# A change to a kernel

A Trainium2 kernel in Tile for eight cores. Each change is traced through the code before it is run; then its result is given, and at the end why.

## The inputs

From the reference program:

~~~python
kernel_name = 'mk_hybrid_d1_jaxref_r8_1381dd'
~~~

The reference program's inputs, by name, type and shape, before any split over the cores:

~~~text
L0_attn_a_x: bfloat16 [8, 512, 128]
L0_attn_a_attn_circuit_params: bfloat16 [16, 8]
L0_attn_a_ffn_circuit_params: bfloat16 [16]
L0_attn_a_w1: bfloat16 [512, 16]
L0_attn_a_b1: bfloat16 [512]
L0_attn_a_w2: bfloat16 [128, 512]
L0_attn_a_b2: bfloat16 [128]
L0_attn_a_gamma1: bfloat16 [128]
L0_attn_a_beta1: bfloat16 [128]
L0_attn_a_gamma2: bfloat16 [128]
L0_attn_a_beta2: bfloat16 [128]
L0_attn_b_wq: bfloat16 [128, 128]
L0_attn_b_wk: bfloat16 [128, 128]
L0_attn_b_wv: bfloat16 [128, 128]
L0_attn_b_wo: bfloat16 [128, 128]
L0_attn_b_rf: bfloat16 [32, 8]
L0_ffn_Wr: bfloat16 [8, 128]
L0_ffn_W1: bfloat16 [8, 128, 512]
L0_ffn_W2: bfloat16 [8, 512, 128]
~~~

## The kernel

This version passes the check below. Parts that the changes do not touch are left out, as marked.

~~~python
import math
import concourse.bass as bass
import concourse.tile as tile
from concourse import mybir
from concourse.kernels.custom_comms.mesh import tile_mesh_allgather_device
F32 = mybir.dt.float32
BF16 = mybir.dt.bfloat16
F16 = mybir.dt.float16
U32 = mybir.dt.uint32
ALU = mybir.AluOpType
ACT = mybir.ActivationFunctionType
AX = mybir.AxisListType
GROUPS = [list(range(8))]
MAGIC = 12582912.0
PI = math.pi
TWO_PI = 2.0 * math.pi
EPS = 1e-5
SIN_2PI = 6.283184
HALF_PI = 1.570796
def input_shard_spec():
    return {"L0_attn_a_x": (("core_a", "core_b", "hbm"), None, None)}
def kernel(tc, ins, outs):
# ... lines 23 to 31 left out
    ):
        def T(shape, dt, name):
            return cst.tile(shape, dt, name=name)
        def bank(tag, name, dt=F32):
            return ps.tile([128, 512 if dt == F32 else 1024], dt, tag=tag, name=name, bufs={"u": 3, "d": 3, "k": 2}[tag])
# ... lines 37 to 46 left out
        def bcast(name):
            t = T([128, 128], BF16, name)
            nc.sync.dma_start(out=t[:], in_=ins[pa + name][:].unsqueeze(0).to_broadcast([128, 128]))
            return t
# ... lines 51 to 73 left out
        nid = T([128, 128], F16, "nid")
        cneg = T([128, 128], BF16, "cneg")
# ... lines 76 to 81 left out
        q0 = [T([128, 2, 17], F32, f"q0{h}") for h in range(2)]
        q1 = [T([128, 2, 17], F32, f"q1{h}") for h in range(2)]
# ... lines 84 to 93 left out
        bm8b = T([128, 16], BF16, "bm8b")
# ... lines 95 to 99 left out
        def consts_route():
            g.iota(iota8[:], pattern=[[1, 8]], base=0, channel_multiplier=0, allow_small_or_imprecise_dtypes=True)
            g.affine_select(out=sut[:], in_=ones[:], compare_op=ALU.is_gt, fill=0.0, base=0, pattern=[[1, 128]], channel_multiplier=-1)
            g.affine_select(out=sui[:], in_=ones[:], compare_op=ALU.is_ge, fill=0.0, base=0, pattern=[[1, 128]], channel_multiplier=-1)
            yield
            g.iota(thr[:], pattern=[[1024, 9]], base=0, channel_multiplier=0, allow_small_or_imprecise_dtypes=True)
            g.memset(ones64[:], 1.0)
            yield
# ... lines 108 to 152 left out
        wT = T([128, 4, 128], BF16, "wT")
        Wp = [T([128, 512], BF16, f"Wp{i}") for i in range(2)]
# ... lines 155 to 191 left out
        def ln(xin, o, tag, mul=1.0):
            mv, rs = yield from ln_stats(xin, tag, mul)
            for t in range(2):
                v.tensor_scalar(out=o[:, t], in0=xin[:, t], scalar1=mv[:, t, 0:1], scalar2=rs[:, t:t + 1], op0=ALU.subtract, op1=ALU.mult)
        def frac(u, o, n, tag):
            t1 = T([128, 2, n], F32, "ca" + tag)
            v.tensor_scalar(out=t1[:], in0=u, scalar1=0.25, scalar2=MAGIC, op0=ALU.add, op1=ALU.add)
            v.scalar_tensor_tensor(out=o, in0=t1[:], scalar=MAGIC, in1=u, op0=ALU.subtract, op1=ALU.subtract)
        def transpose2(src, h, name):
            p = bank("d", "pt" + name, BF16)
            for t in range(2):
                pe.transpose(p[:, t * 128:(t + 1) * 128], src[:, t], ident[:])
            yield
            o = T([128, 256], BF16, "xT" + name)
            v.tensor_copy(o[:], p[:, 0:256])
            return o
        def stage_a(h):
            u = T([128, 2, 128], F32, f"u{h}")
            yield from ln(x[h], u, f"0{h}", TWO_PI * TWO_PI)
            aa = T([128, 2, 128], F32, f"aa{h}")
            frac(u[:], aa[:], 128, f"a{h}")
            aag = aa[:].rearrange("p t (h k) -> p (t h) k", k=8)
            s.activation(d0[h][:, :, 1:8], aag[:, :, 1:8], ACT.Sin, bias=halfpi[:], scale=-SIN_2PI)
            s.activation(d1[h][:, :, 0:1], aag[:, :, 0:1], ACT.Sin, bias=halfpi[:], scale=-SIN_2PI)
            yield
            ao = T([128, 2, 128], F32, f"ao{h}")
            v.tensor_tensor_scan(ao[:].rearrange("p a b -> p (a b)"), d0[h][:].rearrange("p a b -> p (a b)"),
                                 d1[h][:].rearrange("p a b -> p (a b)"), 0.0, op0=ALU.mult, op1=ALU.add)
            z = T([128, 2, 128], F32, f"z{h}")
            v.scalar_tensor_tensor(out=z[:], in0=u[:], scalar=TWO_PI, in1=ao[:], op0=ALU.mult, op1=ALU.add)
            mv, rs = yield from ln_stats(z, f"1{h}")
            uq = T([128, 2, 16], F32, f"uq{h}")
            for t in range(2):
                v.scalar_tensor_tensor(out=uq[:, t], in0=z[:, t, 0:16], scalar=mv[:, t, 0:1], in1=g1q[:], op0=ALU.subtract, op1=ALU.mult)
            for t in range(2):
                v.scalar_tensor_tensor(out=uq[:, t], in0=uq[:, t], scalar=rs[:, t:t + 1], in1=be1q[:], op0=ALU.mult, op1=ALU.add)
            qa = T([128, 2, 16], F32, f"qa{h}")
            frac(uq[:], qa[:], 16, f"q{h}")
            s.activation(q0[h][:, :, 1:16], qa[:, :, 1:16], ACT.Sin, bias=halfpi[:], scale=-SIN_2PI)
            s.activation(q1[h][:, :, 0:1], qa[:, :, 0:1], ACT.Sin, bias=halfpi[:], scale=-SIN_2PI)
            nmr = T([128, 2], F32, f"nmr{h}")
            v.scalar_tensor_tensor(out=nmr[:], in0=mv[:, :, 0], scalar=-1.0, in1=rs[:], op0=ALU.mult, op1=ALU.mult)
            yield
            qq = T([128, 2, 17], BF16, f"qq{h}")
            v.tensor_tensor_scan(qq[:].rearrange("p a b -> p (a b)"), q0[h][:].rearrange("p a b -> p (a b)"),
                                 q1[h][:].rearrange("p a b -> p (a b)"), 0.0, op0=ALU.mult, op1=ALU.add)
            pq = bank("d", f"pq{h}", BF16)
            for t in range(2):
                pe.transpose(pq[0:17, t * 128:(t + 1) * 128], qq[:, t], ident[:])
# ... lines 241 to 243 left out
            for t in range(2):
                s.activation(x1n[:, t], z[:, t], ACT.Identity, bias=nmr[:, t:t + 1], scale=rs[:, t:t + 1])
            x1 = T([128, 2, 128], F32, f"x1{h}")
            g.tensor_tensor(out=x1[:], in0=x1n[:], in1=g1[:].unsqueeze(1).to_broadcast([128, 2, 128]), op=ALU.mult)
            yield
            ph = [bank("u", f"ph{h}{k}") for k in range(2)]
            for j in range(4):
                pe.matmul(ph[j // 2][:, j % 2 * 256:j % 2 * 256 + 256], w1T[:, j], qT[:], start=True, stop=True)
            g.tensor_tensor(out=x1[:], in0=x1[:], in1=be1b[:].unsqueeze(1).to_broadcast([128, 2, 128]), op=ALU.add)
            hT = T([128, 4, 256], BF16, f"hT{h}")
            for k in range(2):
                s.activation(hT[:, 2 * k:2 * k + 2].rearrange("p a b -> p (a b)"), ph[k][:], ACT.Relu)
            yield
            pf = bank("d", f"pf{h}")
            for j in range(4):
                for t in range(2):
                    pe.matmul(pf[:, t * 128:(t + 1) * 128], hT[:, j, t * 128:(t + 1) * 128], w2T[:, j], start=j + t == 0, stop=j == 3, skip_group_check=True)
            y2 = T([128, 2, 128], F32, f"y2{h}")
            v.tensor_add(y2[:], x1[:], pf[:, 0:256].rearrange("p (a b) -> p a b", a=2))
            xa = T([128, 2, 128], F32, f"xa{h}")
            mv, rs = yield from ln_stats(y2, f"2{h}")
            for t in range(2):
                v.scalar_tensor_tensor(out=xa[:, t], in0=y2[:, t], scalar=mv[:, t, 0:1], in1=g2[:], op0=ALU.subtract, op1=ALU.mult)
            for t in range(2):
                v.scalar_tensor_tensor(out=xa[:, t], in0=xa[:, t], scalar=rs[:, t:t + 1], in1=bx[h][:, t], op0=ALU.mult, op1=ALU.add)
            return xa
        class Moe:
            pass
        def moe_begin(tag):
            m = Moe()
            m.tag = tag
            m.xT = [None, None]
            m.mx = T([128, 4, 8], F32, "mx" + tag)
            m.mi = T([128, 4, 8], U32, "mi" + tag)
            m.oh = T([128, 4, 2, 8], F32, "oh" + tag)
            m.cnt = T([128, 4, 8], BF16, "cnt" + tag)
            m.wc = None
            m.hs = {}
            m.units = [(h, e) for h in range(2) for e in range(8)]
            m.nup = m.ndown = 0
            m.pend = []
            return m
        def moe_front(m, h, xin):
            tag = f"{m.tag}{h}"
            xm = T([128, 2, 128], BF16, "xm" + tag)
            yield from ln(xin, xm, "m" + tag)
            yield
            m.xT[h] = yield from transpose2(xm, h, "m" + tag)
            pl = bank("d", "pl" + tag)
            for t in range(2):
                pe.matmul(pl[:, t * 8:(t + 1) * 8], m.xT[h][:, t * 128:(t + 1) * 128], wrT[:], start=True, stop=True)
            yield
            sl = slice(2 * h, 2 * h + 2)
            lg = T([128, 2, 8], F32, "lg" + tag)
            v.tensor_copy(lg[:].rearrange("p a b -> p (a b)"), pl[:, 0:16])
            for t in range(2):
                v.max(m.mx[:, 2 * h + t], lg[:, t])
            for t in range(2):
                v.max_index(m.mi[:, 2 * h + t], m.mx[:, 2 * h + t], lg[:, t])
            v.tensor_tensor(out=m.oh[:, sl], in0=iota8[:].unsqueeze(1).unsqueeze(1).to_broadcast([128, 2, 2, 8]),
                            in1=m.mi[:, sl, 0:2].unsqueeze(3).to_broadcast([128, 2, 2, 8]), op=ALU.is_equal)
            v.tensor_tensor(out=m.cnt[:, sl], in0=m.oh[:, sl, 0], in1=m.oh[:, sl, 1], op=ALU.add)
            yield
        def moe_route(m):
            tag = m.tag
            pc = bank("d", "pc" + tag)
            for t in range(4):
                pe.matmul(pc[:, 0:8], ones[:], m.cnt[:, t], start=t == 0, stop=t == 3)
            mine = T([128, 8], F32, "mine" + tag)
            v.tensor_copy(mine[:], pc[:, 0:8])
            every = T([128, 8, 8], F32, "every" + tag)
            tile_mesh_allgather_device(tc, every[:], mine[:], "R p f -> S p R f", replica_groups=GROUPS)
            yield
            pp = bank("d", "pp" + tag)
            ppv = pp[:, 0:32].rearrange("p (a b) -> p a b", a=4)
            mm = [(3, 0, 4, sut)]
            for t1 in range(3):
                mm.append((t1, 0, t1 + 1, sut))
                mm.append((t1, t1 + 1, 4, sui))
            for i, (t1, lo, hi, mat) in enumerate(mm):
                pe.matmul(ppv[:, lo:hi], mat[:], m.cnt[:, t1:t1 + 1].to_broadcast([128, hi - lo, 8]), start=i == 0, stop=i == len(mm) - 1, skip_group_check=True)
            dl = T([128, 4], F32, "dl" + tag)
            v.tensor_sub(dl[:], m.mx[:, :, 0], m.mx[:, :, 1])
            th = T([128, 4], F32, "th" + tag)
            s.activation(th[:], dl[:], ACT.Tanh, scale=0.5)
            w = T([128, 4, 2], F32, "w" + tag)
            g.tensor_scalar(out=w[:, :, 0], in0=th[:], scalar1=0.5, scalar2=0.5, op0=ALU.mult, op1=ALU.add)
            g.tensor_scalar(out=w[:, :, 1], in0=th[:], scalar1=-0.5, scalar2=0.5, op0=ALU.mult, op1=ALU.add)
            yield
            cx = T([128, 72], F32, "cx" + tag)
            ev = T([128, 8, 8], F32, "ev" + tag)
            v.memset(cx[:, 0:1], 0.0)
            v.tensor_copy(ev[:], every[:].rearrange("p r e -> p e r"))
            v.tensor_tensor_scan(cx[:, 1:65], ones64[:], ev[:].rearrange("p e r -> p (e r)"), 0.0, op0=ALU.mult, op1=ALU.add)
            base = cx[:].rearrange("p (e r) -> p e r", r=8)[:, 0:8, bass.ds(pid, 1)].rearrange("p e r -> p r e")
            pos = T([128, 4, 8], F32, "pos" + tag)
            v.tensor_tensor(out=pos[:], in0=ppv, in1=base.to_broadcast([128, 4, 8]), op=ALU.add)
            pm = T([128, 4, 2, 8], F32, "pm" + tag)
            v.tensor_tensor(out=pm[:], in0=m.oh[:], in1=pos[:].unsqueeze(2).to_broadcast([128, 4, 2, 8]), op=ALU.mult)
            pk = T([128, 4, 2], F32, "pk" + tag)
            v.tensor_reduce(pk[:], pm[:], axis=AX.X, op=ALU.add)
            ge = T([128, 8, 9], F32, "ge" + tag)
            v.tensor_tensor(out=ge[:], in0=pk[:].rearrange("p a b -> p (a b)").unsqueeze(2).to_broadcast([128, 8, 9]),
                            in1=thr[:].unsqueeze(1).to_broadcast([128, 8, 9]), op=ALU.is_ge)
            dd = T([128, 8, 8], F32, "dd" + tag)
            v.tensor_sub(dd[:], ge[:, :, 0:8], ge[:, :, 1:9])
            v.tensor_mul(dd[:], dd[:], w[:].rearrange("p a b -> p (a b)").unsqueeze(2).to_broadcast([128, 8, 8]))
            wc = T([128, 4, 8], F32, "wc" + tag)
            ddv = dd[:].rearrange("p (a k) e -> p a k e", k=2)
            v.tensor_add(wc[:], ddv[:, :, 0], ddv[:, :, 1])
            m.wc = wc
            yield
        def up(m):
            i = m.nup
            m.nup += 1
            h, e = m.units[i]
            w1v = W1[:, e].rearrange("d (p j) -> d p j", j=4)
            ht = hbp.tile([128, 4, 256], BF16, tag="h", name=f"h{e}{h}" + m.tag)
            for k in range(2):
                ph = bank("u", f"pe{e}{h}{k}" + m.tag)
                for j in range(2):
                    pe.matmul(ph[:, j * 256:(j + 1) * 256], w1v[:, :, 2 * k + j], m.xT[h][:], start=True, stop=True)
                s.activation(ht[:, 2 * k:2 * k + 2].rearrange("p a b -> p (a b)"), ph[:], ACT.Gelu)
            m.hs[i] = ht
        def down(m, tag="d", ts=(0, 1)):
# ... lines 369 to 371 left out
            if ts[0] == 0:
                po = bank(tag, f"po{e}{h}" + m.tag)
            else:
                po = bank(tag, f"po{e}{h}x" + m.tag)
            for t in ts:
                for j in range(4):
                    pe.matmul(po[:, t * 128:(t + 1) * 128], ht[:, j, t * 128:(t + 1) * 128], W2[:, e, j], start=j == 0, stop=j == 3)
            m.pend.append((i, po, ts))
            m.ndown += 1
        def combine(m, xa, res=None):
            i, po, ts = m.pend.pop(0)
            h, e = m.units[i]
            for t in ts:
                o = xa[h][:, t]
                if res is not None and e == 7:
                    o = res[h][:, t]
                v.scalar_tensor_tensor(out=o, in0=po[:, t * 128:(t + 1) * 128], scalar=m.wc[:, 2 * h + t, e:e + 1], in1=xa[h][:, t], op0=ALU.mult, op1=ALU.add)
        vv = [None, None]
        kf = [None, None]
        qf = [None, None]
        sc = [None, None]
        xTb = [None, None]
        def round_sub(pu, k, t1):
            v.tensor_scalar(out=t1[:, k * 512:(k + 1) * 512], in0=pu[k][:], scalar1=MAGIC, scalar2=MAGIC, op0=ALU.add, op1=ALU.subtract)
        def features(pu, o, tag):
            t1 = T([128, 1024], F16, "f1" + tag)
            for k in range(2):
                round_sub(pu, k, t1)
            yield
            for k in range(2):
                pe.matmul(pu[k][:], nid[:], t1[:, k * 512:(k + 1) * 512], start=False, stop=True, skip_group_check=True)
            yield
            sh = T([128, 1024], BF16, "sh" + tag)
            for k in range(2):
                c = slice(k * 512, (k + 1) * 512)
                s.activation(sh[:, c], pu[k][:], ACT.Sin, scale=PI)
                s.activation(o[:, 1, c], pu[k][:], ACT.Sin, scale=SIN_2PI)
                v.tensor_mul(o[:, 0, c], sh[:, c], sh[:, c])
            yield
        def b_norms(h, xa):
            tag = f"b{h}"
            xb = T([128, 2, 128], BF16, "xb" + tag)
            yield from ln(xa, xb, tag)
            yield
            xT = yield from transpose2(xb, h, tag)
            xTb[h] = xT
            yield
        def b_scales(h):
            tag = f"b{h}"
            xT = xTb[h]
            pqk = bank("d", "pqk" + tag)
            for i in range(2):
                pe.matmul(pqk[:, i * 256:(i + 1) * 256], wT[:, i], xT[:], start=True, stop=True)
            yield
            sq = T([128, 2, 256], F16, "sq" + tag)
            s.activation(sq[:].rearrange("p a b -> p (a b)"), pqk[:], ACT.Square)
            yield
            pn = bank("d", "pnn" + tag)
            for t in range(2):
                for i in range(2):
                    o = (t * 2 + i) * 16
                    pe.matmul(pn[:, o:o + 16], sq[:, i, t * 128:(t + 1) * 128], bm8b[:], start=True, stop=True)
                pe.matmul(pn[:, 128 + t * 128:256 + t * 128], xT[:, t * 128:(t + 1) * 128], wT[:, 2], start=True, stop=True)
            yield
            th = T([128, 64], F32, "bth" + tag)
            s.activation(th[:], pn[:, 0:64], ACT.Tanh, scale=1.0 / 32.0)
            a = T([128, 64], F32, "bea" + tag)
            b = T([128, 64], F32, "beb" + tag)
            e = g if h else v
            e.tensor_scalar(out=b[:], in0=th[:], scalar1=1.0, scalar2=None, op0=ALU.add)
            e.tensor_scalar(out=a[:], in0=th[:], scalar1=-1.0, scalar2=1.0, op0=ALU.mult, op1=ALU.add)
            v.reciprocal(b[:], b[:])
            t = T([128, 2, 2, 16], F32, "sc" + tag)
            tf = t[:].rearrange("p t i h -> p (t i h)")
            e.tensor_tensor(out=a[:], in0=a[:], in1=b[:], op=ALU.mult)
            if h:
                yield
                for k in range(3):
                    g.tensor_tensor(out=tf if k == 2 else a[:], in0=a[:], in1=a[:], op=ALU.mult)
            else:
                yield
                for k in range(3):
                    s.activation(tf if k == 2 else a[:], a[:], ACT.Square)
            iq = T([128, 2, 16], F32, "iq" + tag)
            g.tensor_scalar(out=iq[:], in0=t[:, :, 0], scalar1=1e6, scalar2=1e-30, op0=ALU.mult, op1=ALU.max)
            v.reciprocal(iq[:], iq[:])
            iqs[h] = iq
            vv[h] = T([128, 2, 16, 8], F32, "vv" + tag)
            v.tensor_copy(vv[h][:].rearrange("p t h d -> p (t h d)"), pn[:, 128:384])
            sc[h] = t
            yield
        def b_keys(h):
            xT = xTb[h]
            pu = [bank("u" if h else "k", f"puk{h}{t}") for t in range(2)]
            for t in range(2):
                pe.matmul(pu[t][:], xT[:, t * 128:(t + 1) * 128], Wp[1][:], start=True, stop=True, skip_group_check=True)
            yield
            kf[h] = T([128, 2, 1024], BF16, f"kf{h}")
            yield from features(pu, kf[h], f"k{h}")
        def b_queries(h):
            xT = xTb[h]
            pu = [bank("u", f"puq{h}{k}") for k in range(2)]
            for gg in range(4):
                pe.matmul(pu[gg // 2][:, gg % 2 * 256:gg % 2 * 256 + 256], Wp[0][:, gg * 128:(gg + 1) * 128], xT[:], start=gg % 2 == 0, stop=True, skip_group_check=True)
            yield
            qf[h] = T([128, 2, 1024], BF16, f"qf{h}")
            yield from features(pu, qf[h], f"q{h}")
        vp = [None, None]
        iqs = [None, None]
        def b_vp(h):
            t = T([128, 2, 16, 9], BF16, f"vp{h}")
            v.tensor_tensor(out=t[:, :, :, 0:8], in0=vv[h][:], in1=sc[h][:, :, 1].unsqueeze(3).to_broadcast([128, 2, 16, 8]), op=ALU.mult)
            v.tensor_copy(t[:, :, :, 8], sc[h][:, :, 1])
            vp[h] = t
        kv = T([128, 2, 4, 4, 9], BF16, "kv")
        pkv = [None]
        def b_kv_half(h):
            if h == 0:
                pkv[0] = bank("k", "pkv")
            p = pkv[0]
            for t in range(2):
                for c in range(2):
                    for gg in range(4):
                        o = (c * 4 + gg) * 36
                        rhs = vp[h][:, t, gg * 4:(gg + 1) * 4].rearrange("p a b -> p (a b)")
                        pe.matmul(p[:, o:o + 36], kf[h][:, c, t * 512 + gg * 128:t * 512 + (gg + 1) * 128], rhs,
                                  start=h + t + c + gg == 0, stop=h + t == 2, skip_group_check=True)
                pe.matmul(p[:, 0:144], cneg[:], vp[h][:, t].rearrange("p a b -> p (a b)"), start=False, stop=False, skip_group_check=True)
        def b_kv():
            for c in range(2):
                v.tensor_tensor(out=kv[:, c], in0=pkv[0][:, c * 144:(c + 1) * 144].rearrange("p (a h e) -> p a h e", a=4, h=4),
                                in1=kvm[:, c].unsqueeze(1).unsqueeze(3).to_broadcast([128, 4, 4, 9]), op=ALU.mult)
        def b_out(h, xa):
            pn = bank("d", f"pnum{h}")
            for t in range(2):
                pe.matmul(pn[:, t * 144:(t + 1) * 144], cneg[:], kv[:, 0].rearrange("p g a b -> p (g a b)"), start=t == 0, stop=False, skip_group_check=True)
                for gg in range(4):
                    o = pn[:, t * 144 + gg * 36:t * 144 + (gg + 1) * 36]
                    sl = slice(gg * 256 + t * 128, gg * 256 + (t + 1) * 128)
                    kc = kv[:, 0, gg].rearrange("p a b -> p (a b)")
                    ks = kv[:, 1, gg].rearrange("p a b -> p (a b)")
                    pe.matmul(o, qf[h][:, 0, sl], kc, start=False, stop=False, skip_group_check=True)
                    pe.matmul(o, qf[h][:, 1, sl], ks, start=False, stop=True, skip_group_check=True)
            yield
            pv = pn[:, 0:288].rearrange("p (t h e) -> p t h e", t=2, h=16)
            z = T([128, 2, 16], F32, f"zz{h}")
            v.tensor_tensor(out=z[:], in0=pv[:, :, :, 8], in1=iqs[h][:], op=ALU.max)
            v.reciprocal(z[:], z[:])
            att = T([128, 2, 16, 8], BF16, f"att{h}")
            v.tensor_tensor(out=att[:], in0=pv[:, :, :, 0:8], in1=z[:].unsqueeze(3).to_broadcast([128, 2, 16, 8]), op=ALU.mult)
            yield
            aT = yield from transpose2(att[:].rearrange("p t h d -> p t (h d)"), h, f"o{h}")
            po = bank("d", f"po_att{h}")
            for t in range(2):
                pe.matmul(po[:, t * 128:(t + 1) * 128], aT[:, t * 128:(t + 1) * 128], wT[:, 3], start=True, stop=True)
            yield
            v.tensor_add(xa[:], xa[:], po[:, 0:256].rearrange("p (a b) -> p a b", a=2))
        def step(gen, n=1):
            for _ in range(n):
                if next(gen, "end") == "end":
                    return False
            return True
        def drain(gen):
            while step(gen):
                pass
        def alternate(*gens):
            gens = list(gens)
            while gens:
                gens = [q for q in gens if step(q)]
        xa = [None, None]
        m1 = moe_begin("a")
        m2 = moe_begin("b")
        res = [T([128, 2, 128], BF16, f"res{h}") for h in range(2)]
        ov = out.rearrange("r (p t) d -> p r t d", p=128)
        def finish(h, ts):
            n = len(ts)
            allr = T([128, 8, n * 128], BF16, f"allr{h}{ts[0]}")
            tile_mesh_allgather_device(tc, allr[:], res[h][:, ts[0]:ts[0] + n].rearrange("p a b -> p (a b)"), "R p f -> S p R f",
                                       replica_groups=GROUPS, stream=f"out{h}{ts[0]}")
            nc.sync.dma_start(out=ov[:, :, 2 * h + ts[0]:2 * h + ts[0] + n], in_=allr[:].rearrange("p r (t d) -> p r t d", t=n))
        def chain_a(h):
            xa[h] = yield from stage_a(h)
            yield
            yield from moe_front(m1, h, xa[h])
        def chain_b(h):
            yield from b_out(h, xa[h])
            yield
            yield from moe_front(m2, h, xa[h])
        def lead(gen, n=1):
            with tc.high_priority(offset=LEAD):
                return step(gen, n)
        nwarm = [0]
        def warm(n, cols=512):
            nwarm[0] += 1
            p = bank("u", f"warm{nwarm[0]}")
            for _ in range(n):
                pe.matmul(p[:, 0:cols], ident[:], ones[:].unsqueeze(1).to_broadcast([128, cols // 128, 128]), start=True, stop=True)
        def moe_start(m, c0, c1, ahead):
            while m.xT[0] is None:
                lead(c0)
            up(m)
            lead(c0)
            for _ in range(ahead):
                up(m)
            while m.xT[1] is None:
                step(c1)
            while lead(c0):
                pass
            up(m)
            drain(c1)
            r = moe_route(m)
            with tc.high_priority(offset=LEAD):
                step(r)
                up(m)
                step(r)
            up(m)
            down(m, "k")
            up(m)
            down(m, "k")
            up(m)
            down(m)
            while m.nup < 9:
                up(m)
            lead(r, 99)
        def moe_pair(m, res=None):
            if m.nup < 16:
                up(m)
            if m.pend:
                combine(m, xa, res)
            while m.ndown < m.nup and (m.nup - m.ndown > LAG or m.nup == 16):
                down(m)
                combine(m, xa, res)
                if m.nup == 16:
                    break
            if m.ndown >= 8:
                while m.pend:
                    combine(m, xa, res)
        LEAD = 80
        LAG = 5
        with tc.manual_schedule(engines={pe.engine, s.engine}):
            c0, c1, pr = chain_a(0), chain_a(1), prep_a()
            lead(c0)
            step(pr)
            for i in range(4):
                lead(c0)
                step(c1)
                step(pr, 3)
                if i == 2:
                    drain(pr)
                    pb_gen = prep_b()
                    step(pb_gen, 5)
            lead(c0)
            step(c1)
            lead(c0)
            step(c1)
            drain(pb_gen)
            warm(4)
            lead(c0)
            step(c1)
            warm(5)
            lead(c0)
            step(c1)
            while m1.xT[0] is None:
                lead(c0)
                warm(1)
            moe_start(m1, c0, c1, 3)
            while m1.ndown < 8:
                moe_pair(m1)
            n0 = b_norms(0, xa[0])
            step(n0)
            moe_pair(m1)
            step(n0)
            moe_pair(m1)
            moe_pair(m1)
            step(n0)
            moe_pair(m1)
            drain(n0)
            while m1.ndown < 16:
                moe_pair(m1)
            n1 = b_norms(1, xa[1])
            lead(n1)
            k0, c0, q0 = b_keys(0), b_scales(0), b_queries(0)
            s.preload_act_table_set("silu_and_others")
            step(k0)
            step(k0)
            step(c0)
            step(k0)
            step(c0)
            step(q0)
            step(k0)
            step(q0)
            step(c0)
            step(q0)
            step(c0)
            drain(q0)
            lead(n1)
            warm(5)
            lead(n1)
            warm(1)
            lead(n1)
            k1, c1, q1 = b_keys(1), b_scales(1), b_queries(1)
            lead(n1)
            lead(c1)
            lead(k1)
            lead(k1)
            lead(c1)
            lead(c1)
            drain(c0)
            b_vp(0)
            b_kv_half(0)
            lead(k1)
            lead(c1)
            lead(k1)
            step(q1)
            step(q1)
            lead(c1, 9)
            with tc.high_priority(offset=LEAD):
                b_vp(1)
            lead(k1)
            step(q1)
            warm(2)
            b_kv_half(1)
            with tc.high_priority(offset=LEAD):
                b_kv()
            drain(q1)
            c0, c1 = chain_b(0), chain_b(1)
            lead(c0)
            lead(c0)
            step(c1)
            warm(1)
            lead(c0)
            warm(1)
            lead(c0)
            step(c1)
            step(c1)
            warm(1)
            step(c1)
            warm(8)
            lead(c0)
            step(c1)
            lead(c0)
            warm(1)
            moe_start(m2, c0, c1, 2)
            while m2.ndown < 8:
                moe_pair(m2, res)
            while m2.pend:
                combine(m2, xa, res)
            finish(0, (0, 1))
            while m2.nup < 16:
                moe_pair(m2, res)
            first = m2.ndown
            for t in range(2):
                m2.ndown = first
                while m2.ndown < 16:
                    down(m2, ts=(t,))
                    combine(m2, xa, res)
                finish(1, (t,))
~~~

## The check

Each version is built for the chip and then run in the instruction-level simulator with its race detector on. The run must end, and the outputs must be finite and agree with the reference within bounds. A version can fail by a data race, a semaphore race, a deadlock, NaN or inf, wrong values, a read of memory that it has not written, or a refusal by the build. The simulator fills memory that was never written with NaN and refuses most reads of bytes that still belong to an earlier tile. Tile gives a tile its slot at its first write; tiles of one tag take their slots in the order in which the code first writes them, while other ready work may be reordered; a deadlock over slots is found when the kernel is built.

## Change 1, to the kernel above

~~~diff
--- before.py
+++ after.py
@@ -386,122 +386,103 @@
                 if res is not None and e == 7:
                     o = res[h][:, t]
                 v.scalar_tensor_tensor(out=o, in0=po[:, t * 128:(t + 1) * 128], scalar=m.wc[:, 2 * h + t, e:e + 1], in1=xa[h][:, t], op0=ALU.mult, op1=ALU.add)
-        vv = [None, None]
-        kf = [None, None]
-        qf = [None, None]
-        sc = [None, None]
         xTb = [None, None]
-        def round_sub(pu, k, t1):
-            v.tensor_scalar(out=t1[:, k * 512:(k + 1) * 512], in0=pu[k][:], scalar1=MAGIC, scalar2=MAGIC, op0=ALU.add, op1=ALU.subtract)
-        def features(pu, o, tag):
-            t1 = T([128, 1024], F16, "f1" + tag)
-            for k in range(2):
-                round_sub(pu, k, t1)
-            yield
-            for k in range(2):
-                pe.matmul(pu[k][:], nid[:], t1[:, k * 512:(k + 1) * 512], start=False, stop=True, skip_group_check=True)
-            yield
-            sh = T([128, 1024], BF16, "sh" + tag)
-            for k in range(2):
-                c = slice(k * 512, (k + 1) * 512)
-                s.activation(sh[:, c], pu[k][:], ACT.Sin, scale=PI)
-                s.activation(o[:, 1, c], pu[k][:], ACT.Sin, scale=SIN_2PI)
-                v.tensor_mul(o[:, 0, c], sh[:, c], sh[:, c])
-            yield
         def b_norms(h, xa):
             tag = f"b{h}"
             xb = T([128, 2, 128], BF16, "xb" + tag)
             yield from ln(xa, xb, tag)
             yield
-            xT = yield from transpose2(xb, h, tag)
-            xTb[h] = xT
-            yield
-        def b_scales(h):
-            tag = f"b{h}"
-            xT = xTb[h]
-            pqk = bank("d", "pqk" + tag)
-            for i in range(2):
-                pe.matmul(pqk[:, i * 256:(i + 1) * 256], wT[:, i], xT[:], start=True, stop=True)
-            yield
-            sq = T([128, 2, 256], F16, "sq" + tag)
-            s.activation(sq[:].rearrange("p a b -> p (a b)"), pqk[:], ACT.Square)
-            yield
-            pn = bank("d", "pnn" + tag)
-            for t in range(2):
+            xTb[h] = yield from transpose2(xb, h, tag)
+        class Feat:
+            def __init__(self, h, keys):
+                self.h, self.keys = h, keys
+                self.tag = f"{'k' if keys else 'q'}{h}"
+                self.o = T([128, 2, 1024], BF16, "fo" + self.tag)
+                self.t1 = T([128, 1024], F16, "f1" + self.tag)
+                self.sh = T([128, 1024], BF16, "sh" + self.tag)
+            def mm(self, k):
+                xT = xTb[self.h]
+                if k == 0:
+                    self.pu = []
+                self.pu.append(bank("k" if self.keys and (self.h == 0 or k == 1) else "u", f"pu{self.tag}{k}"))
+                if self.keys:
+                    pe.matmul(self.pu[k][:], xT[:, k * 128:(k + 1) * 128], Wp[1][:], start=True, stop=True, skip_group_check=True)
+                else:
+                    for j in range(2):
+                        gg = 2 * k + j
+                        pe.matmul(self.pu[k][:, j * 256:(j + 1) * 256], Wp[0][:, gg * 128:(gg + 1) * 128], xT[:], start=j == 0, stop=True, skip_group_check=True)
+            def rnd(self, k):
+                v.tensor_scalar(out=self.t1[:, k * 512:(k + 1) * 512], in0=self.pu[k][:], scalar1=MAGIC, scalar2=MAGIC, op0=ALU.add, op1=ALU.subtract)
+            def sub(self, k):
+                pe.matmul(self.pu[k][:], nid[:], self.t1[:, k * 512:(k + 1) * 512], start=False, stop=True, skip_group_check=True)
+            def sins(self):
+                for k in range(2):
+                    s.activation(self.sh[:, k * 512:(k + 1) * 512], self.pu[k][:], ACT.Sin, scale=PI)
+                for k in range(2):
+                    s.activation(self.o[:, 1, k * 512:(k + 1) * 512], self.pu[k][:], ACT.Sin, scale=SIN_2PI)
+            def sq(self, k, e):
+                c = slice(k * 512, (k + 1) * 512)
+                e.tensor_tensor(out=self.o[:, 0, c], in0=self.sh[:, c], in1=self.sh[:, c], op=ALU.mult)
+        class Scale:
+            def __init__(self, h):
+                self.h = h
+                self.tag = f"b{h}"
+                self.vp = T([128, 2, 16, 9], BF16, f"vp{h}")
+                self.t = T([128, 2, 2, 16], F32, f"sc{h}")
+                self.iq = T([128, 2, 16], F32, f"iq{h}")
+            def mm_qk(self):
+                self.pqk = bank("d", "pqk" + self.tag)
                 for i in range(2):
-                    o = (t * 2 + i) * 16
-                    pe.matmul(pn[:, o:o + 16], sq[:, i, t * 128:(t + 1) * 128], bm8b[:], start=True, stop=True)
-                pe.matmul(pn[:, 128 + t * 128:256 + t * 128], xT[:, t * 128:(t + 1) * 128], wT[:, 2], start=True, stop=True)
-            yield
-            th = T([128, 64], F32, "bth" + tag)
-            s.activation(th[:], pn[:, 0:64], ACT.Tanh, scale=1.0 / 32.0)
-            a = T([128, 64], F32, "bea" + tag)
-            b = T([128, 64], F32, "beb" + tag)
-            e = g if h else v
-            e.tensor_scalar(out=b[:], in0=th[:], scalar1=1.0, scalar2=None, op0=ALU.add)
-            e.tensor_scalar(out=a[:], in0=th[:], scalar1=-1.0, scalar2=1.0, op0=ALU.mult, op1=ALU.add)
-            v.reciprocal(b[:], b[:])
-            t = T([128, 2, 2, 16], F32, "sc" + tag)
-            tf = t[:].rearrange("p t i h -> p (t i h)")
-            e.tensor_tensor(out=a[:], in0=a[:], in1=b[:], op=ALU.mult)
-            if h:
-                yield
+                    pe.matmul(self.pqk[:, i * 256:(i + 1) * 256], wT[:, i], xTb[self.h][:], start=True, stop=True)
+            def square(self):
+                self.sq = T([128, 2, 256], F16, "sq" + self.tag)
+                s.activation(self.sq[:].rearrange("p a b -> p (a b)"), self.pqk[:], ACT.Square)
+            def mm_n(self):
+                self.pn = pn = bank("d", "pnn" + self.tag)
+                for t in range(2):
+                    for i in range(2):
+                        o = (t * 2 + i) * 16
+                        pe.matmul(pn[:, o:o + 16], self.sq[:, i, t * 128:(t + 1) * 128], bm8b[:], start=True, stop=True)
+                    pe.matmul(pn[:, 128 + t * 128:256 + t * 128], xTb[self.h][:, t * 128:(t + 1) * 128], wT[:, 2], start=True, stop=True)
+            def tanh(self):
+                self.th = T([128, 64], F32, "bth" + self.tag)
+                s.activation(self.th[:], self.pn[:, 0:64], ACT.Tanh, scale=1.0 / 32.0)
+            def ratio(self):
+                self.a = T([128, 64], F32, "bea" + self.tag)
+                b = T([128, 64], F32, "beb" + self.tag)
+                v.tensor_scalar(out=b[:], in0=self.th[:], scalar1=1.0, scalar2=None, op0=ALU.add)
+                v.tensor_scalar(out=self.a[:], in0=self.th[:], scalar1=-1.0, scalar2=1.0, op0=ALU.mult, op1=ALU.add)
+                v.reciprocal(b[:], b[:])
+                v.tensor_tensor(out=self.a[:], in0=self.a[:], in1=b[:], op=ALU.mult)
+            def power(self):
                 for k in range(3):
-                    g.tensor_tensor(out=tf if k == 2 else a[:], in0=a[:], in1=a[:], op=ALU.mult)
-            else:
-                yield
-                for k in range(3):
-                    s.activation(tf if k == 2 else a[:], a[:], ACT.Square)
-            iq = T([128, 2, 16], F32, "iq" + tag)
-            g.tensor_scalar(out=iq[:], in0=t[:, :, 0], scalar1=1e6, scalar2=1e-30, op0=ALU.mult, op1=ALU.max)
-            v.reciprocal(iq[:], iq[:])
-            iqs[h] = iq
-            vv[h] = T([128, 2, 16, 8], F32, "vv" + tag)
-            v.tensor_copy(vv[h][:].rearrange("p t h d -> p (t h d)"), pn[:, 128:384])
-            sc[h] = t
-            yield
-        def b_keys(h):
-            xT = xTb[h]
-            pu = [bank("u" if h else "k", f"puk{h}{t}") for t in range(2)]
-            for t in range(2):
-                pe.matmul(pu[t][:], xT[:, t * 128:(t + 1) * 128], Wp[1][:], start=True, stop=True, skip_group_check=True)
-            yield
-            kf[h] = T([128, 2, 1024], BF16, f"kf{h}")
-            yield from features(pu, kf[h], f"k{h}")
-        def b_queries(h):
-            xT = xTb[h]
-            pu = [bank("u", f"puq{h}{k}") for k in range(2)]
-            for gg in range(4):
-                pe.matmul(pu[gg // 2][:, gg % 2 * 256:gg % 2 * 256 + 256], Wp[0][:, gg * 128:(gg + 1) * 128], xT[:], start=gg % 2 == 0, stop=True, skip_group_check=True)
-            yield
-            qf[h] = T([128, 2, 1024], BF16, f"qf{h}")
-            yield from features(pu, qf[h], f"q{h}")
-        vp = [None, None]
-        iqs = [None, None]
-        def b_vp(h):
-            t = T([128, 2, 16, 9], BF16, f"vp{h}")
-            v.tensor_tensor(out=t[:, :, :, 0:8], in0=vv[h][:], in1=sc[h][:, :, 1].unsqueeze(3).to_broadcast([128, 2, 16, 8]), op=ALU.mult)
-            v.tensor_copy(t[:, :, :, 8], sc[h][:, :, 1])
-            vp[h] = t
+                    s.activation(self.t[:].rearrange("p t i h -> p (t i h)") if k == 2 else self.a[:], self.a[:], ACT.Square)
+            def values(self):
+                g.tensor_copy(self.vp[:, :, :, 8], self.t[:, :, 1])
+                v.tensor_tensor(out=self.vp[:, :, :, 0:8], in0=self.pn[:, 128:384].rearrange("p (t h d) -> p t h d", t=2, h=16),
+                                in1=self.t[:, :, 1].unsqueeze(3).to_broadcast([128, 2, 16, 8]), op=ALU.mult)
+            def floor(self):
+                g.tensor_scalar(out=self.iq[:], in0=self.t[:, :, 0], scalar1=1e6, scalar2=1e-30, op0=ALU.mult, op1=ALU.max)
+                v.reciprocal(self.iq[:], self.iq[:])
         kv = T([128, 2, 4, 4, 9], BF16, "kv")
         pkv = [None]
-        def b_kv_half(h):
+        def b_kv_half(h, K, S):
             if h == 0:
                 pkv[0] = bank("k", "pkv")
             p = pkv[0]
             for t in range(2):
-                for c in range(2):
+                pe.matmul(p[:, 0:144], cneg[:], S.vp[:, t].rearrange("p a b -> p (a b)"), start=h + t == 0, stop=False, skip_group_check=True)
+                for c in (1, 0):
                     for gg in range(4):
                         o = (c * 4 + gg) * 36
-                        rhs = vp[h][:, t, gg * 4:(gg + 1) * 4].rearrange("p a b -> p (a b)")
-                        pe.matmul(p[:, o:o + 36], kf[h][:, c, t * 512 + gg * 128:t * 512 + (gg + 1) * 128], rhs,
-                                  start=h + t + c + gg == 0, stop=h + t == 2, skip_group_check=True)
-                pe.matmul(p[:, 0:144], cneg[:], vp[h][:, t].rearrange("p a b -> p (a b)"), start=False, stop=False, skip_group_check=True)
+                        rhs = S.vp[:, t, gg * 4:(gg + 1) * 4].rearrange("p a b -> p (a b)")
+                        pe.matmul(p[:, o:o + 36], K.o[:, c, t * 512 + gg * 128:t * 512 + (gg + 1) * 128], rhs,
+                                  start=False, stop=h + t == 2, skip_group_check=True)
         def b_kv():
             for c in range(2):
                 v.tensor_tensor(out=kv[:, c], in0=pkv[0][:, c * 144:(c + 1) * 144].rearrange("p (a h e) -> p a h e", a=4, h=4),
                                 in1=kvm[:, c].unsqueeze(1).unsqueeze(3).to_broadcast([128, 4, 4, 9]), op=ALU.mult)
-        def b_out(h, xa):
+        def b_out(h, xa, Q, S):
             pn = bank("d", f"pnum{h}")
             for t in range(2):
                 pe.matmul(pn[:, t * 144:(t + 1) * 144], cneg[:], kv[:, 0].rearrange("p g a b -> p (g a b)"), start=t == 0, stop=False, skip_group_check=True)
@@ -510,12 +491,12 @@
                     sl = slice(gg * 256 + t * 128, gg * 256 + (t + 1) * 128)
                     kc = kv[:, 0, gg].rearrange("p a b -> p (a b)")
                     ks = kv[:, 1, gg].rearrange("p a b -> p (a b)")
-                    pe.matmul(o, qf[h][:, 0, sl], kc, start=False, stop=False, skip_group_check=True)
-                    pe.matmul(o, qf[h][:, 1, sl], ks, start=False, stop=True, skip_group_check=True)
+                    pe.matmul(o, Q.o[:, 0, sl], kc, start=False, stop=False, skip_group_check=True)
+                    pe.matmul(o, Q.o[:, 1, sl], ks, start=False, stop=True, skip_group_check=True)
             yield
             pv = pn[:, 0:288].rearrange("p (t h e) -> p t h e", t=2, h=16)
             z = T([128, 2, 16], F32, f"zz{h}")
-            v.tensor_tensor(out=z[:], in0=pv[:, :, :, 8], in1=iqs[h][:], op=ALU.max)
+            v.tensor_tensor(out=z[:], in0=pv[:, :, :, 8], in1=S.iq[:], op=ALU.max)
             v.reciprocal(z[:], z[:])
             att = T([128, 2, 16, 8], BF16, f"att{h}")
             v.tensor_tensor(out=att[:], in0=pv[:, :, :, 0:8], in1=z[:].unsqueeze(3).to_broadcast([128, 2, 16, 8]), op=ALU.mult)
@@ -538,6 +519,7 @@
             gens = list(gens)
             while gens:
                 gens = [q for q in gens if step(q)]
+        K, Q, S = [], [], []
         xa = [None, None]
         m1 = moe_begin("a")
         m2 = moe_begin("b")
@@ -554,7 +536,7 @@
             yield
             yield from moe_front(m1, h, xa[h])
         def chain_b(h):
-            yield from b_out(h, xa[h])
+            yield from b_out(h, xa[h], Q[h], S[h])
             yield
             yield from moe_front(m2, h, xa[h])
         def lead(gen, n=1):
@@ -567,17 +549,18 @@
             for _ in range(n):
                 pe.matmul(p[:, 0:cols], ident[:], ones[:].unsqueeze(1).to_broadcast([128, cols // 128, 128]), start=True, stop=True)
         def moe_start(m, c0, c1, ahead):
-            while m.xT[0] is None:
+            if m.xT[0] is None:
+                while m.xT[0] is None:
+                    lead(c0)
+                up(m)
                 lead(c0)
-            up(m)
-            lead(c0)
-            for _ in range(ahead):
+                for _ in range(ahead):
+                    up(m)
+                while m.xT[1] is None:
+                    step(c1)
                 up(m)
-            while m.xT[1] is None:
-                step(c1)
             while lead(c0):
                 pass
-            up(m)
             drain(c1)
             r = moe_route(m)
             with tc.high_priority(offset=LEAD):
@@ -648,70 +631,103 @@
             drain(n0)
             while m1.ndown < 16:
                 moe_pair(m1)
-            n1 = b_norms(1, xa[1])
-            lead(n1)
-            k0, c0, q0 = b_keys(0), b_scales(0), b_queries(0)
-            s.preload_act_table_set("silu_and_others")
-            step(k0)
-            step(k0)
-            step(c0)
-            step(k0)
-            step(c0)
-            step(q0)
-            step(k0)
-            step(q0)
-            step(c0)
-            step(q0)
-            step(c0)
-            drain(q0)
-            lead(n1)
-            warm(5)
-            lead(n1)
-            warm(1)
-            lead(n1)
-            k1, c1, q1 = b_keys(1), b_scales(1), b_queries(1)
-            lead(n1)
-            lead(c1)
-            lead(k1)
-            lead(k1)
-            lead(c1)
-            lead(c1)
-            drain(c0)
-            b_vp(0)
-            b_kv_half(0)
-            lead(k1)
-            lead(c1)
-            lead(k1)
-            step(q1)
-            step(q1)
-            lead(c1, 9)
-            with tc.high_priority(offset=LEAD):
-                b_vp(1)
-            lead(k1)
-            step(q1)
-            warm(2)
-            b_kv_half(1)
-            with tc.high_priority(offset=LEAD):
+            with tc.manual_schedule(engines={v.engine, g.engine}):
+                n1 = b_norms(1, xa[1])
+                step(n1)
+                s.preload_act_table_set("silu_and_others")
+                for h in range(2):
+                    K.append(Feat(h, True))
+                    Q.append(Feat(h, False))
+                    S.append(Scale(h))
+                K0, K1, Q0, Q1, S0, S1 = *K, *Q, *S
+                K0.mm(0)
+                K0.mm(1)
+                Q0.mm(0)
+                Q0.mm(1)
+                K0.rnd(0)
+                K0.sub(0)
+                S0.mm_qk()
+                S0.square()
+                K0.rnd(1)
+                K0.sub(1)
+                S0.mm_n()
+                K0.sins()
+                step(n1)
+                Q0.rnd(0)
+                Q0.sub(0)
+                warm(2)
+                step(n1)
+                step(n1)
+                K0.sq(0, g)
+                K0.sq(1, g)
+                Q0.rnd(1)
+                K1.mm(0)
+                K1.mm(1)
+                Q0.sub(1)
+                S0.tanh()
+                S1.mm_qk()
+                S1.square()
+                Q0.sins()
+                K1.rnd(0)
+                K1.sub(0)
+                K1.rnd(1)
+                S1.mm_n()
+                K1.sub(1)
+                S0.ratio()
+                S0.power()
+                S1.tanh()
+                K1.sins()
+                S1.ratio()
+                S1.power()
+                S0.values()
+                Q1.mm(0)
+                Q1.mm(1)
+                b_kv_half(0, K0, S0)
+                Q1.rnd(0)
+                Q1.sub(0)
+                K1.sq(0, v)
+                Q1.rnd(1)
+                Q1.sub(1)
+                K1.sq(1, v)
+                S1.values()
+                Q0.sq(0, g)
+                Q0.sq(1, g)
+                Q1.sins()
+                S0.floor()
+                S1.floor()
+                warm(2)
+                b_kv_half(1, K1, S1)
                 b_kv()
-            drain(q1)
-            c0, c1 = chain_b(0), chain_b(1)
-            lead(c0)
-            lead(c0)
-            step(c1)
-            warm(1)
-            lead(c0)
-            warm(1)
-            lead(c0)
-            step(c1)
-            step(c1)
-            warm(1)
-            step(c1)
-            warm(8)
-            lead(c0)
-            step(c1)
-            lead(c0)
-            warm(1)
-            moe_start(m2, c0, c1, 2)
+                Q1.sq(0, v)
+                Q1.sq(1, v)
+                c0, c1 = chain_b(0), chain_b(1)
+                step(c0)
+                step(c1)
+                step(c0)
+                step(c0)
+                step(c1)
+                step(c1)
+                step(c0)
+                step(c1)
+                step(c0)
+                step(c0)
+                warm(2)
+                step(c1)
+                step(c1)
+                warm(6)
+                step(c0)
+                step(c0)
+                warm(2)
+                step(c0)
+                up(m2)
+                step(c1)
+                step(c1)
+                up(m2)
+                step(c0)
+                step(c1)
+                up(m2)
+                step(c1)
+                moe_start(m2, c0, c1, 0)
             while m2.ndown < 8:
                 moe_pair(m2, res)
             while m2.pend:
~~~

### Trace

1. Hunks in order.
- The generators `features`, `b_scales`, `b_keys`, `b_queries`, `b_vp` become classes `Feat` and `Scale`. PSUM tags k, u, d; tiles `fo*`, `f1*`, `sh*`, `vp*`, `sc*`, `iq*`.
- `b_norms` loses its last `yield`.
- `b_kv_half` issues the `cneg` matmul first and takes c in the order 1, 0.
- `b_out` and `chain_b` take `Q[h]`, `S[h]`.
- `moe_start` skips its front when `m.xT[0]` exists, and moves one `up(m)` before the `lead(c0)` loop.
- The main schedule is rewritten under `tc.manual_schedule(engines={v.engine, g.engine})`, ending with `moe_start(m2, c0, c1, 0)`.

2. Generator counts: is `xTb[1]` set before `K1.mm(0)` indexes it? `ln_stats` is left out; call its yields n. `b_norms` yields n times, once after `ln`, once in `transpose2`, so the assignment happens at step n+3. Four `step(n1)` calls precede `K1.mm(0)`, so n must be at most 1. Separately, `up(m2)` needs `m2.xT[0]`. `chain_b(0)` yields four times in `b_out`, once after it, then n, one and one more; `xT[0]` is set at step n+8. The calls of `step(c0)` before the first `up(m2)` number nine. Both independent counts come out exact at n=1. The old five leads bound n by 2 only. The printed lines fit n=1 without proving it; this is a residual unknown.

3. Tag k, two slots. `K0.mm(0)`, `K0.mm(1)` take both. `K1.mm(1)` (h=1, k=1) asks for the third tile; `K0.sins()` is the last reader of the first two and is placed earlier, needing only `K0.sub(0)` and `K0.sub(1)`, also earlier. `pkv` takes the other slot. The two `down(m,"k")` follow `K1.sins()` and `b_kv()`, the last readers. No request waits on a later line.

4. Tag u, three slots. `Q0.mm(0)`, `Q0.mm(1)` hold two, `warm(2)` the third. `K1.mm(0)` is the fourth. Would it wait for `Q0.sins()`, which needs `Q0.sub(1)`, behind it on TensorE? With slots taken in strict rotation that would be a cycle. Slots come from a free pool at the first write, and the warm tile has no reader and no later access, so its slot is the free one. Then `Q1.mm(0)` and `Q1.mm(1)` need two slots: `Q0.sins()` precedes them and frees both. The next `warm(2)` uses `K1`'s slot, read last by `K1.sins()`. The warms in the chain come after `Q1.sins()`. Closed by the free slot.

5. Tag d, three slots. Order: pqk0, pnn0, pt(b1), pqk1, pnn1. pnn0 lives until `S0.values()`. pqk0 ends with `S0.square()`, pt with the copy in the fourth `step(n1)`, so pqk1 and pnn1 have slots. pnn1 ends with `S1.values()`, before `pnum0`.
Chain: pnum0, pnum1, pt o0 fill three; pt o1 comes after att0 has read pnum0; po_att0 after att1 has read pnum1; po_att1 after aT0 is copied. Then pt m0, pl0, pt m1 are three; pl1 follows the copy of pt m0 and the `lg` copy of pl0. In `moe_route`, pc ends at `mine`, pp stays until `pos`, and one `down(m)` on d precedes `lead(r, 99)`: at most pp and po, with a slot spare.

6. Engine order. Could fixing VectorE and GpSimd order close a cycle? Every producer of the new block stands earlier in the text than its consumer: `rnd` before `sub`, `sub` before `sins`, `sins` before `sq`, `tanh`–`ratio`–`power` before `values`, `floor` before `b_out`. In-order queues along one program order cannot cycle when slot releases also precede. How a nested `manual_schedule` treats the mesh all-gather inside is not printed.

7. Accumulation in `b_kv_half`. First trip h=0, t=0: `cneg` writes p[:,0:144] with start=True. Then c=1 writes columns 144 to 287 with start=False. Are those bits clear? The Trainium skill's PSUM page says that a first matmul clears the written-bits of the whole 2 KiB bank on its quadrants, so these overwrite, while c=0 (columns 0 to 143) adds onto `cneg`. Middle trip h=0,t=1 and last h=1,t=1 add everywhere; stop falls on the last trip's feature matmuls. The same terms are summed in another order, float32, within rounding.

8. `Feat`. Key banks: one matmul of 512 columns with start. Query banks: j=0 starts, j=1 lands on cleared columns 256 to 511 and overwrites. `sub` adds through `nid` onto set bits. `rnd` reads the bank before `sub` writes it; both touch the same tile, so Tile orders them. `o[:,1]` comes from `sins`, `o[:,0]` from both `sq` calls: K0 on g, K1 on v, Q0 on g, Q1 on v, all before the matmuls that read them.

9. Operands. `g` touches `sh`, `o`, `vp`, `t`, `iq`: all SBUF, no PSUM, as the Trainium skill's PSUM page requires of GpSimd. `S.values()` on VectorE reads one PSUM tensor (`pn[:,128:384]`, 2·16·8 = 256 elements) and one SBUF broadcast; one PSUM input is legal. Its output is `vp[:,:,:,0:8]` while g writes column 8 of the same tile: disjoint elements, and both precede the PE read under tile dependencies. In-place `Square` on `a` is an elementwise read and write by one instruction.

10. Values of `Scale`. `ratio` gives (1−th)/(1+th); `power` squares three times, the last into `t`: the eighth power, as before for h=0, and g's three products gave the same for h=1. `iq` has the old formula. `vp` now multiplies `pn` directly rather than the float32 copy `vv`: the same numbers.

11. `moe_start`. First model: the loop before the call has already set `m1.xT[0]`, so the block with its 1+3+1 ups is skipped and only the two in route come before the first down, against seven before. Second: three ups outside, two in route, five before the first down, against six before. Later 9 ups with 3 downs leave six, no more than before. Unit 8, the first with h=1, comes after `drain(c1)`, so `xT[1]` exists. With `xT[0]` set, the skipped block and zero `ahead` agree.

12. Names and space. `fo` replaces `kf`/`qf`, same size; `vv` disappears, so SBUF shrinks. Whether a left-out line already names a tile `sc0` or `iq0` is not visible; the printed names do not clash. `K`, `Q`, `S` are filled before `chain_b` is called.

13. Weighing. No printed line yields a fault. The riskiest new access is `K1.mm(0)` taking a u slot while both `Q0` banks are live; the pool slot released by the reader-less `warm(2)` closes it. Next is the exact step count for `xTb[1]`, which two counts fit at n=1. The forecast is a pass, with residual risk of a slot deadlock or a build failure.

Verdict before the run: it passes the check (chance of passing: 84 in 100).

### Result

The version passed the check.

## Why change 1 passed

A near version deadlocked:

~~~text
concourse.bass_interp.DeadlockException: Deadlock detected!
Tile puk11_984 (needed by I-986, InstMatmult from kernel.py::408) is waiting for a slot of tag 'u' of pool 'ps' (bufs=3); all of that tag's slots are held by puk10_983, puq00_942, puq01_943.
If the tiles on a line above must be live at the same time, raise bufs= for their tag or give some of them another tag.
Core 0, ins I-987, InstMatmult from kernel.py::416 deadlocked waiting for instruction I-986, InstMatmult from kernel.py::408 to start in instruction I-987
Core 0, ins I-991, InstMatmult from kernel.py::435 deadlocked waiting for instruction I-987, InstMatmult from kernel.py::416 to start in instruction I-991
[cut]
~~~

From that version to this one:

~~~diff
--- before.py
+++ after.py
@@ -404,5 +404,6 @@
                 xT = xTb[self.h]
                 if k == 0:
-                    self.pu = [bank("k" if self.keys and self.h == 0 else "u", f"pu{self.tag}{j}") for j in range(2)]
+                    self.pu = []
+                self.pu.append(bank("k" if self.keys and (self.h == 0 or k == 1) else "u", f"pu{self.tag}{k}"))
                 if self.keys:
                     pe.matmul(self.pu[k][:], xT[:, k * 128:(k + 1) * 128], Wp[1][:], start=True, stop=True, skip_group_check=True)
~~~

The easiest break was the second key bank of h=1. Tag `u` has three slots, and when `K1.mm(0)` and `K1.mm(1)` are issued both `Q0` banks are live: `Q0.sub(1)` and then `Q0.sins()` come later in the text. `K1.mm(0)` takes the third slot, left by the reader-less `warm(2)`. In the near version `K1.mm(1)` also drew from `u`. The message shows this exactly: `puk11_984` waits while `puk10_983`, `puq00_942` and `puq01_943` hold all three slots. Freeing a `Q0` bank needs `Q0.sub(1)`, which stands behind the stuck matmul in the hand-fixed TensorE order. I-987 waits for I-986 to start and is likely `Q0.sub(1)`; I-991 is likely `S1.mm_qk()`.

The new condition `self.keys and (self.h == 0 or k == 1)` sends that bank to tag `k`. Its two slots belonged to `K0`, whose last readers, `K0.sins()`, stand earlier and need only `K0.sub(0)` and `K0.sub(1)`, earlier still. `pkv` takes the other slot.

The rule, from the message and the code: in a fixed order, when all of a tag's slots are held, the release of at least one of them must not depend on work placed behind the tile that wants it.

On a chip. No chip run of this version is shown, and a pass in the simulator leaves that open.

The trace in hindsight. The forecast was right. Step 3 decided it, placing `K1.mm(1)` on tag `k` after `K0.sins()`; step 4 supplied the other half, three `u` slots with `Q0` holding two. Step 13 ranked `K1.mm(0)` riskiest; the near version's message shows that tile holding its slot (`puk10_983`) and its sibling blocked.

One detail of step 1 is false: it lists `b_vp` among the generators, but `b_vp` has no `yield` and is a plain function. Nothing later rests on it.

Step 2 rested on the left-out `ln_stats`; its counts (assignment at n+3 against four calls, n+8 against nine) recount correctly, and the pass settles that `xTb[1]` and `m2.xT[0]` exist in time. It also settles the doubts in step 6 about the nested `manual_schedule` and in step 12 about tile names, for this build.

To carry over. When a hand-ordered schedule interleaves tiles of two stages on one PSUM tag, count the live tiles at each new first write and check, where no slot is free, that the last reader of at least one held tile does not depend on that write or on work placed behind it in the hand-fixed engine order.
